# A change to a kernel

A Trainium2 kernel in Tile for eight cores. Each change is traced through the code before it is run; then its result is given, and at the end why.

## The inputs

From the reference program:

~~~python
kernel_name = 'mk_prb_d1_jaxref_r8_0e9f28'
_drawn_inputs = setup_float32
def setup_float32(seed: int=0):
    np.random.seed(seed)
    _w = jnp.asarray
    def _L0_attn_setup():
        import jax, jax.numpy as jnp
        import numpy as np
        N_EMBD = 128
        N_HEAD = 16
        HEAD_DIM = N_EMBD // N_HEAD
        LATENT_DIM = N_EMBD // 2
        B, T = (4, 256)
        key = jax.random.key(0)
        ks = jax.random.split(key, 5)
        def init(k, fan_in, fan_out):
            bound = 1.0 / np.sqrt(fan_in)
            return jax.random.uniform(k, (fan_in, fan_out), jnp.float32, -bound, bound)
        return {'x': jax.random.normal(ks[0], (B, T, N_EMBD), jnp.float32), 'Wc_down': init(ks[1], N_EMBD, LATENT_DIM), 'Wq_up': init(ks[2], LATENT_DIM, N_EMBD), 'Wkv_up': init(ks[3], LATENT_DIM, 2 * HEAD_DIM), 'Wc_proj': init(ks[4], N_EMBD, N_EMBD)}
    _L0_attn_in = _L0_attn_setup()
    def _L0_ffn_setup():
        import jax, jax.numpy as jnp
        import numpy as np
        B, S, D = (2, 256, 128)
        E, K, DFF = (8, 2, 4 * 128)
        EPS_GATE = 1e-08
        EPS_LN = 1e-05
        key = jax.random.key(0)
        ks = jax.random.split(key, 4)
        scaled = lambda k, shape, fan: jax.random.normal(k, shape, jnp.float32) / np.sqrt(fan).astype(np.float32)
        return {'x': jax.random.normal(ks[0], (B, S, D), jnp.float32), 'Wg': scaled(ks[1], (D, E), D), 'bg': jnp.zeros((E,), jnp.float32), 'W1': scaled(ks[2], (E, D, DFF), D), 'b1': jnp.zeros((E, DFF), jnp.float32), 'W2': scaled(ks[3], (E, DFF, D), DFF), 'b2': jnp.zeros((E, D), jnp.float32), 'gamma': jnp.ones((D,), jnp.float32), 'beta': jnp.zeros((D,), jnp.float32)}
    _L0_ffn_in = _L0_ffn_setup()
    _d = {'L0_attn_x': _L0_attn_in['x'], 'L0_attn_Wc_down': _L0_attn_in['Wc_down'], 'L0_attn_Wq_up': _L0_attn_in['Wq_up'], 'L0_attn_Wkv_up': _L0_attn_in['Wkv_up'], 'L0_attn_Wc_proj': _L0_attn_in['Wc_proj'], 'L0_ffn_Wg': _L0_ffn_in['Wg'], 'L0_ffn_bg': _L0_ffn_in['bg'], 'L0_ffn_W1': _L0_ffn_in['W1'], 'L0_ffn_b1': _L0_ffn_in['b1'], 'L0_ffn_W2': _L0_ffn_in['W2'], 'L0_ffn_b2': _L0_ffn_in['b2'], 'L0_ffn_gamma': _L0_ffn_in['gamma'], 'L0_ffn_beta': _L0_ffn_in['beta']}
    _x0 = _d['L0_attn_x']
    _d['L0_attn_x'] = jax.random.normal(jax.random.fold_in(jax.random.key(0), 1), (16, 512, 128), dtype=_x0.dtype)
    del _x0
    return _d
def setup_float32(seed=0):
    import zlib
    import numpy as np
    out = dict(_drawn_inputs(seed))
    spreads = {'L0_ffn_bg': (0.0, 0.435),
     'L0_ffn_b1': (0.0, 0.8),
     'L0_ffn_b2': (0.0, 0.605),
     'L0_ffn_gamma': (1.0, 0.6),
     'L0_ffn_beta': (0.0, 0.8)}
    factors = {'L0_attn_Wc_down': 3.915,
     'L0_attn_Wq_up': 8.0,
     'L0_attn_Wkv_up': 3.992,
     'L0_attn_Wc_proj': 3.981}
    for name, (base, spread) in spreads.items():
        noise = np.random.default_rng([zlib.crc32(name.encode()), seed]).standard_normal(out[name].shape)
        drawn = base * np.exp(spread * noise) if base else spread * noise
        out[name] = jnp.asarray(drawn.astype(out[name].dtype))
    for name, factor in factors.items():
        out[name] = (out[name] * factor).astype(out[name].dtype)
    return out
def setup_inputs():
    return {k: jnp.asarray(v).astype(jnp.bfloat16) for k, v in setup_float32(0).items()}
~~~

## The kernel

This version passes the check below. Parts that the changes do not touch are left out, as marked.

~~~python
import numpy as np
import ml_dtypes
import concourse.bass as bass
import concourse.tile as tile
from concourse import mybir
F32 = mybir.dt.float32
BF = mybir.dt.bfloat16
F16 = mybir.dt.float16
ACTF = mybir.ActivationFunctionType
ALU = mybir.AluOpType
AX = mybir.AxisListType
NB = 2
# ... lines 13 to 18 stand in the diff
MANUAL = {mybir.EngineType.PE, mybir.EngineType.Activation, mybir.EngineType.DVE}
def _consts(nc):
    ident = np.eye(128, dtype=np.float16)
    p = np.arange(128)
    r = np.arange(32)
    em = np.zeros((128, 4, 128), np.float32)
    for a in range(4):
# ... lines 26 to 36 stand in the diff
    wx = np.zeros((4, 8, 128), np.float32)
    for a in range(4):
        ind[a] = np.tile(t // 32 == a, 8)
        dm[p % 32 == 28 + a, :] = np.where(t // 32 > a, -BIG, 0.0)[None, :]
        wx[a, 0:2, p % 32 == 28 + a] = BIG
        for i in range(3):
            wx[a, 2 + 2 * i:4 + 2 * i, p % 32 == 24 + i] = -1.0
# ... lines 44 to 58 stand in the diff
            tc.psum_pool(name="ps", bufs=1) as ps:
        x_sb = ap.tile([128, NTB, 128], BF, name="x_sb")
        xv = x_d.rearrange("b (i p) c -> p (b i) c", p=128)
        for h in range(4):
            (nc.sync if h % 2 == 0 else nc.scalar).dma_start(out=x_sb[:, 2 * h:2 * h + 2, :], in_=xv[:, 2 * h:2 * h + 2, :])
# ... lines 64 to 70 stand in the diff
        nc.scalar.activation(out=warm[:], in_=warm[:], func=ACTF.Gelu)
        def load(name, shape, dt, src):
            t = wp.tile(shape, dt, name=name)
            nc.sync.dma_start(out=t[:], in_=src)
# ... lines 75 to 83 stand in the diff
        latT = ap.tile([68, NB, 512], F16, name="latT")
        nc.sync.dma_start(out=latT[64:68].rearrange("p b t -> p (b t)"), in_=d_ind[:, :])
        wall = wp.tile([68, 8, 4, 32], BF, name="wall")
        nc.gpsimd.memset(wall[0:64], 0.0)
        nc.sync.dma_start(out=wall[64:68].rearrange("p x j r -> p x (j r)"), in_=d_wx[:, :].rearrange("p (x r) -> p x r", x=8))
        wqv = wq[:].rearrange("p (j i d) -> p j i d", j=4, i=4)
        nc.gpsimd.tensor_copy(out=wall[0:64, 0, :, 0:24].rearrange("p j (i d) -> p j i d", i=3), in_=wqv[:, :, 0:3, :])
        nc.gpsimd.tensor_copy(out=wall[0:64, 1, :, 0:8], in_=wqv[:, :, 3, :])
# ... lines 92 to 108 stand in the diff
        m_all = ap.tile([128, NTB, 160], F16, name="m_all")
        nc.gpsimd.memset(m_all[:], 0.0)
        vaug = ap.tile([128, NTB, 16], F16, name="vaug")
        nc.gpsimd.memset(vaug[:], 1.0)
        with tc.manual_schedule(engines=MANUAL):
            def rstd_of(var_ap, n, tag):
                t = kp.tile([128, n], F32, tag="ve" + tag, name="ve" + tag)
                nc.vector.tensor_scalar(out=t[:], in0=var_ap, scalar1=1e-5, scalar2=None, op0=ALU.add)
                r = kp.tile([128, n], F32, tag="rs" + tag, name="rs" + tag)
                nc.gpsimd.tensor_tensor(out=r[:], in0=t[:], in1=pm[:, 14:15].broadcast_to([128, n]), op=ALU.pow)
                return r
            xn = ap.tile([128, NTB, 128], F16, name="xn")
            xT = ap.tile([128, NTB, 128], F16, name="xT")
            qx = ap.tile([128, 2, NB, 512], F16, name="qx")
            km = ap.tile([128, NB, 3, 512], F16, name="km")
            kd = ap.tile([128, NB, 3, 512], F16, name="kd")
            wav = wall[:].rearrange("p x j r -> p x (j r)")
            stats = []
            def big():
                return ps.tile([128, 2, 512], F32, tag="a", bufs=2, name="big")
            for b in range(NB):
                st = kp.tile([128, 4, 6], F32, tag="st")
                mv = kp.tile([128, 4, 2], F32, tag="mv")
                for i in range(4):
                    nc.vector.bn_stats(out=st[:, i, :], in_=x_sb[:, 4 * b + i, :])
                for i in range(4):
                    nc.vector.bn_aggr(out=mv[:, i, :], in_=st[:, i, :])
                stats.append((mv, rstd_of(mv[:, :, 1], 4, "x")))
            def xn_b(b):
                mv, rs = stats[b]
                tp = ps.tile([128, 4, 128], F16, tag="sm", bufs=1, name="tp")
                for i in range(4):
                    nc.vector.tensor_scalar(out=xn[:, 4 * b + i, :], in0=x_sb[:, 4 * b + i, :], scalar1=mv[:, i, 0:1],
                                            scalar2=rs[:, i:i + 1], op0=ALU.subtract, op1=ALU.mult)
                    nc.tensor.transpose(out=tp[:, i, :], in_=xn[:, 4 * b + i, :], identity=ident[:])
                nc.scalar.copy(out=xT[:, 4 * b:4 * b + 4, :], in_=tp[:])
            def lat_b(b):
                lp = ps.tile([64, 512], F32, tag="sm", bufs=1, name="lp")
# ... lines 147 to 157 left out
                vp = ps.tile([128, 4, 8], F32, tag="sm", bufs=1, name="vp")
# ... lines 159 to 176 left out
            b1h = ap.tile([32, 128], F16, name="b1h")
            b1T = ap.tile([128, 32], F32, name="b1T")
            def b1_job():
                nc.vector.tensor_copy(out=b1h[:], in_=b1r[:])
                b1p = ps.tile([128, 32], F16, tag="sm", bufs=1, name="b1p")
                nc.tensor.transpose(out=b1p[:], in_=b1h[:], identity=ident[0:32, 0:32])
                nc.vector.tensor_copy(out=b1T[:], in_=b1p[:])
# ... lines 184 to 186 left out
            ixf = ap.tile([128, NTB, 2], F32, name="ixf")
            pe8 = ap.tile([128, NTB, 8], F32, name="pe8")
            th = ap.tile([128, NTB, 8], F32, name="th")
            sm = ap.tile([128, NTB], F32, name="sm")
# ... lines 191 to 201 stand in the diff
                for t in range(NTB):
                    nc.tensor.matmul(gp[:, t, :], lhsT=xT[:, t, :], rhs=wg[:], start=(t == 0), stop=(t == NTB - 1),
                                     skip_group_check=True)
                nc.vector.tensor_tensor(out=lg[:], in0=gp[:], in1=bgb[:, None, :].broadcast_to([128, NTB, 8]), op=ALU.add)
            gate_steps.append(gate_0)
# ... lines 207 to 209 left out
            gate_steps.append(gate_1)
            def gate_2():
                nc.vector.tensor_copy(out=ixf[:], in_=ix8[:, :, 0:2])
            gate_steps.append(gate_2)
            def gate_3():
                nc.vector.tensor_tensor(out=pe8[:], in0=mx8[:], in1=mx8[:, :, 0:1].broadcast_to([128, NTB, 8]), op=ALU.subtract)
            gate_steps.append(gate_3)
            def gate_4():
                nc.scalar.activation(out=th[:], in_=pe8[:], func=ACTF.Tanh, scale=0.5)
            gate_steps.append(gate_4)
            def gate_5():
                nc.vector.tensor_scalar(out=pe8[:], in0=th[:], scalar1=-1.0, scalar2=1.0, op0=ALU.mult, op1=ALU.add)
            gate_steps.append(gate_5)
            def gate_6():
                nc.vector.reciprocal(out=pe8[:], in_=pe8[:])
            gate_steps.append(gate_6)
            def gate_7():
                nc.vector.scalar_tensor_tensor(out=pe8[:], in0=th[:], scalar=1.0, in1=pe8[:], op0=ALU.add, op1=ALU.mult)
            gate_steps.append(gate_7)
            def gate_8():
                nc.vector.tensor_reduce(out=sm[:], in_=pe8[:], axis=AX.X, op=ALU.add)
            gate_steps.append(gate_8)
            def gate_9():
                nc.vector.reciprocal(out=rsm[:], in_=sm[:])
            gate_steps.append(gate_9)
            def gate_10():
                nc.vector.tensor_tensor(out=w12[:], in0=pe8[:, :, 0:2], in1=rsm[:, :, None].broadcast_to([128, NTB, 2]), op=ALU.mult)
            gate_steps.append(gate_10)
            def gate_11():
                nc.vector.tensor_reduce(out=den[:], in_=w12[:], axis=AX.X, op=ALU.add)
            gate_steps.append(gate_11)
            def gate_12():
                nc.vector.tensor_scalar(out=den[:], in0=den[:], scalar1=1e-8, scalar2=None, op0=ALU.add)
            gate_steps.append(gate_12)
            def gate_13():
                nc.vector.reciprocal(out=den[:], in_=den[:])
            gate_steps.append(gate_13)
# ... lines 247 to 276 stand in the diff
            tq = proj(0, (0, 1))
            nc.scalar.copy(out=qx[:, :, 0, :], in_=tq[:])
            gate_0()
            gate_1()
            tk = proj(0, (2, 3))
            nc.vector.tensor_copy(out=kd[:, 0, 0, :], in_=tk[:, 1])
            nc.vector.tensor_copy(out=km[:, 0, 0, :], in_=tk[:, 0])
            lat_b(1)
            tk = proj(0, (4, 6))
            nc.scalar.copy(out=km[:, 0, 1:3, :], in_=tk[:])
# ... lines 287 to 327 stand in the diff
                    nc.vector.bn_stats(out=st[:, t, :], in_=acc[:, t, :])
                for t in range(NTB):
                    nc.vector.bn_aggr(out=mv[:, t, :], in_=st[:, t, :])
                rs = rstd_of(mv[:, :, 1], NTB, "f")
                for t in range(NTB):
                    nc.vector.tensor_scalar(out=acc[:, t, :], in0=acc[:, t, :], scalar1=mv[:, t, 0:1],
                                            scalar2=rs[:, t:t + 1], op0=ALU.subtract, op1=ALU.mult)
                nc.gpsimd.tensor_tensor(out=acc[:], in0=acc[:], in1=gam[:, None, :].broadcast_to([128, NTB, 128]), op=ALU.mult)
                nc.gpsimd.tensor_tensor(out=acc[:], in0=acc[:], in1=xb[:], op=ALU.add)
            osb = [ap.tile([128, NB, 128], BF, name=f"osb{n}") for n in range(NT)]
            every = [ap.tile([128, 8, NB, 128], BF, name=f"every{n}") for n in range(NT)]
            out_v = out.rearrange("(r b) (i p) c -> i p r b c", r=8, p=128)
            n_out = [0] * NT
            yT_all = ap.tile([128, NTB, 128], F16, name="yT_all")
# ... lines 342 to 345 left out
            def s1_parts(b, tb, i0, J0):
# ... lines 347 to 350 left out
                s1 = [ps.tile([128, 512], F32, tag="d", bufs=3, name="s1") for _ in range(2)]
                rr = [slice(32 * (J0 + j), 32 * (J0 + j) + 32) for j in range(2)]
# ... lines 353 to 390 left out
                mp = ps.tile([128, 2, 128], F16, tag="sm", bufs=1, name="mp")
# ... lines 392 to 396 left out
            def s2_parts(b, tb, sb, J0, q2, P):
# ... lines 398 to 414 left out
                def fin():
                    nc.scalar.activation(out=P[:, sb, 4 * J0:4 * J0 + 8, :].rearrange("p (j i) t -> p j i t", j=2), in_=ts, func=ACTF.Exp,
                                         scale=float(1.0 / np.sqrt(8.0)))
                return parts, fin
            def pv_job(b, tb, sb, P, ya):
                for h in range(16):
                    nc.tensor.matmul(ya[:, h, :], lhsT=P[:, sb, h, :], rhs=vaug[:, 4 * b + sb, 0:9],
                                     start=(sb == 0 and h == 0), stop=(sb == tb and h == 15), skip_group_check=True)
            def fin_a(b, tb, ya):
                rl = kp.tile([128, 16], F32, tag="rl", name="rl")
                nc.vector.reciprocal(out=rl[:], in_=ya[:, :, 8])
                yn = kp.tile([128, 16, 8], F16, tag="yn", name="yn")
                nc.vector.tensor_tensor(out=yn[:], in0=ya[:, :, 0:8], in1=rl[:, :, None].broadcast_to([128, 16, 8]), op=ALU.mult)
                return yn
            def fin_b(b, tb, yn):
                yt_p = ps.tile([128, 128], F16, tag="sm", bufs=1, name="yt_p")
                nc.tensor.transpose(out=yt_p[:], in_=yn[:].rearrange("p a b -> p (a b)"), identity=ident[:])
                nc.vector.tensor_copy(out=yT_all[:, 4 * b + tb, :], in_=yt_p[:])
            def out_job(g):
                op = ps.tile([128, 128], F32, tag="sm", bufs=1, name="op")
                nc.tensor.matmul(op[:], lhsT=yT_all[:, g, :], rhs=wpj[:], start=True, stop=True)
                b, tb = divmod(g, NT)
                nc.vector.tensor_tensor(out=osb[tb][:, b, :], in0=op[:], in1=acc[:, g, :], op=ALU.add)
                n_out[tb] += 1
                if n_out[tb] == NB:
                    cc.remote_dma_broadcast_einops(every[tb][:].rearrange("p r b c -> p r (b c)"), osb[tb][:].rearrange("p b c -> p (b c)"),
                                                   remote_sem=cc.sems[tb], repeat="R p f -> S p R f")
# ... lines 442 to 456 stand in the diff
                for n, (b, tb) in enumerate(steps):
                    for i0 in {3: (0, 3, 1, 2), 2: (0, 3, 1, 2), 1: (0, 2), 0: (0,)}[tb]:
                        for J0 in (0, 2):
# ... lines 460 to 468 stand in the diff
                pvq = list(range(len(steps)))
                fin_pending, outs_q = [], []
                mq = list(range(len(steps)))
                b1_parts = list(finish_b1_steps)
                sm_free = 0.0
                norm_at = None
                def use(pe, eng, durs, bufs, ready=0.0):
                    idx = sorted(range(len(bufs)), key=lambda i: bufs[i])[:len(durs)]
                    st = max(T["PE"], ready, bufs[idx[-1]])
                    T["PE"] = st + pe
                    for i, d in zip(idx, durs):
                        T[eng] = max(T[eng], T["PE"] + 0.1) + d
                        bufs[i] = T[eng] + 0.1
                    return T[eng]
                while s1q or hq or yq or s2q or pvq or fin_pending or outs_q or norm_at is None:
                    pe = T["PE"]
                    d1, d2 = sorted(D)[:2]
                    a1 = min(A)
                    cand = []
                    s2_ok = bool(s2q) and s2q[0][0] in q2_at and not hq and s2q[0][0] <= pvq[0] + 1
# ... lines 489 to 499 stand in the diff
                        cand.append((max(pe, s1_end[mq[0]], sm_free), -1.0, "m"))
                    if pvq and pvq[0] in ex_end:
                        cand.append((max(pe, ex_end[pvq[0]], sm_free), -2.0, "pv"))
                    if fin_pending:
# ... lines 504 to 511 stand in the diff
                        x1 = x2 = None
                        if s1q and s2_ok and max(d2, s2_at) <= max(pe, st) + 0.35:
                            x1, x2 = s1q[0], s2q[0]
                            if x1[2] == x2[2]:
                                if len(s2q) > 1 and s2q[1][:2] == x2[:2]:
                                    x2 = s2q[1]
                                elif len(s1q) > 1 and s1q[1][:2] == x1[:2]:
                                    x1 = s1q[1]
                        elif name == "s1":
# ... lines 521 to 524 left out
                        if x1:
                            b, tb = steps[x1[0]]
                            while b == 1 and b1_parts:
                                b1_parts.pop(0)()
                            parts.append(s1_parts(b, tb, x1[1], x1[2]))
                            s1q.remove(x1)
                        if x2:
                            n, sb, J0 = x2
                            b, tb = steps[n]
                            if n not in Ps:
                                Ps[n] = pp.tile([128, 4, 16, 128], BF, tag="P", name="P")
# ... lines 536 to 539 left out
                        if x1:
                            dd = 0.6 if steps[x1[0]][1] != 2 else 0.47
                            e = use(pt, "DVE", (dd, dd), D)
# ... lines 543 to 546 left out
                            if b1_parts and T["DVE"] > 2.0:
                                b1_parts.pop(0)()
                                T["PE"] += 0.5
                                T["DVE"] = max(T["DVE"], T["PE"]) + 1.0
                        if x2:
                            e = use(pt, "ACT", (0.92,), A, q2_at[x2[0]]) + 0.1
                            s2_left[x2[0]] -= 1
# ... lines 554 to 569 stand in the diff
                        q2s[n] = m_job(*steps[n])
                        T["PE"] = st + 0.2
                        T["DVE"] = max(T["DVE"], T["PE"] + 0.1) + 0.25
                        sm_free = q2_at[n] = T["DVE"] + 0.1
                    elif name == "pv":
                        n = pvq.pop(0)
                        b, tb = steps[n]
                        ya = ps.tile([128, 16, 9], F32, tag="sm", bufs=1, name="ya")
                        for sb in range(tb + 1):
                            pv_job(b, tb, sb, Ps[n], ya)
                        T["PE"] = st + 0.1 + 0.45 * (tb + 1)
                        yn = fin_a(b, tb, ya)
                        T["DVE"] = max(T["DVE"], T["PE"] + 0.1) + 0.45
                        sm_free = T["DVE"] + 0.1
                        fin_pending.append((T["DVE"] + 0.1, b, tb, yn))
                    elif name == "fin":
                        _, b, tb, yn = fin_pending.pop(0)
                        fin_b(b, tb, yn)
                        T["PE"] = st + 0.15
                        T["DVE"] = max(T["DVE"], T["PE"] + 0.1) + 0.2
                        sm_free = T["DVE"] + 0.1
                        outs_q.append((sm_free, 4 * b + tb))
                    elif name == "out":
                        _, g = outs_q.pop(0)
# ... lines 594 to 597 left out
            with tc.collective(replica_groups=[list(range(8))], shared_outs=[e[:] for e in every], sems=NT) as cc:
                nc.gpsimd.tensor_tensor(out=xb[:], in0=x_sb[:], in1=bet[:, None, :].broadcast_to([128, NTB, 128]), op=ALU.add)
                schedule()
~~~

## The check

Each version is built for the chip and then run in the instruction-level simulator with its race detector on. The run must end, and the outputs must be finite and agree with the reference within bounds. A version can fail by a data race, a semaphore race, a deadlock, NaN or inf, wrong values, a read of memory that it has not written, or a refusal by the build. The simulator fills memory that was never written with NaN and refuses most reads of bytes that still belong to an earlier tile. Tile gives a tile its slot at its first write; tiles of one tag take their slots in the order in which the code first writes them, while other ready work may be reordered; a deadlock over slots is found when the kernel is built.

## Change 1, to the kernel above

~~~diff
--- before.py
+++ after.py
@@ -13,6 +13,7 @@
 NT = 4
 NTB = NB * NT
 NE = 8
+NT256 = 15
 def input_shard_spec():
     return {"L0_attn_x": (("core_a", "core_b", "hbm"), None, None)}
 BIG = 59904.0
@@ -26,11 +27,16 @@
         em[p, a, 32 * a + p % 32] = 1.0
     tri1 = np.where(r[None, :] > (p % 32)[:, None], -1e30, 0.0)
     tri2 = np.where(r[None, :] < (p % 32)[:, None], -1e30, 0.0)
-    big = np.concatenate([em.reshape(128, -1), tri1, tri2], 1)
-    pm = np.zeros((128, 16), np.float32)
-    pm[:, 6:14] = np.arange(8)[None, :]
-    pm[:, 14] = -0.5
-    pm[:, 15] = np.e
+    pm = np.zeros((128, 112), np.float32)
+    pm[:, 0:8] = np.arange(8)
+    pm[:, 8] = -0.5
+    pm[:, 16:24] = 256.0 * np.arange(8)
+    pm[:, 24:88] = 256.0 * np.tril(np.ones((8, 8)), -1).reshape(1, 64)
+    pm[:, 88:112] = 256.0 * np.arange(24)
+    low = np.triu(np.ones((128, 128)), 1)
+    iota = np.tile(np.arange(NT256 * 8, dtype=np.float16), (128, 1))
+    tok = (p[:, None] + 128 * np.arange(8)[None, :]).astype(np.float16)
+    big = np.concatenate([em.reshape(128, -1), tri1, tri2, low], 1)
     t = np.arange(128)
     ind = np.zeros((4, 1024), np.float16)
     dm = np.zeros((128, 128), np.float16)
@@ -44,15 +50,16 @@
             for c in range(4):
                 if a > c:
                     wx[a, 3 + 2 * i, p % 32 == 28 + c] = -BIG
-    return (nc.inline_tensor(np.concatenate([ident, dm], 1), name="c_ih"),
+    return (nc.inline_tensor(np.concatenate([ident, dm, iota, tok], 1), name="c_ih"),
             nc.inline_tensor(big.astype(ml_dtypes.bfloat16), name="c_big"),
             nc.inline_tensor(pm, name="c_pm"),
             nc.inline_tensor(ind, name="c_ind"),
-            nc.inline_tensor(wx.astype(ml_dtypes.bfloat16).reshape(4, 1024), name="c_wx"))
+            nc.inline_tensor(wx.astype(ml_dtypes.bfloat16).reshape(4, 1024), name="c_wx"),
+            nc.inline_tensor(np.ones((1, 1024), np.float16), name="c_one"))
 def kernel(tc, ins, outs):
     nc = tc.nc
     out = outs[0]
-    d_ih, d_big, d_pm, d_ind, d_wx = _consts(nc)
+    d_ih, d_big, d_pm, d_ind, d_wx, d_one = _consts(nc)
     x_d = ins["L0_attn_x"]
     with tc.sbuf_pool(name="w", bufs=1) as wp, tc.sbuf_pool(name="act", bufs=1) as ap, \
             tc.sbuf_pool(name="work", bufs=3) as kp, tc.sbuf_pool(name="pp", bufs=2) as pp, \
@@ -64,7 +71,7 @@
         wz = wp.tile([128, 512], BF, name="wz")
         nc.vector.memset(wz[:], 0.0)
         wps = ps.tile([128, 512], F32, tag="sm", bufs=1, name="wps")
-        for i in range(10):
+        for i in range(12):
             nc.tensor.matmul(wps[:], lhsT=wz[:, 0:128], rhs=wz[:], start=True, stop=True)
         warm = wp.tile([128, 1], F32, name="warm")
         nc.vector.memset(warm[:], 0.0)
@@ -75,9 +82,9 @@
             return t
         def row_bc(name, n):
             return ins[name].rearrange("(o e) -> o e", o=1).broadcast_to([128, n])
-        pm = load("pm", [128, 16], F32, d_pm[:, :])
-        cih = load("cih", [128, 2, 128], F16, d_ih[:, :].rearrange("p (a b) -> p a b", a=2))
-        ident, dm = cih[:, 0], cih[:, 1]
+        pm = load("pm", [128, 112], F32, d_pm[:, :])
+        cih = load("cih", [128, 384], F16, d_ih[:, :])
+        ident, dm, iota, tok = cih[:, 0:128], cih[:, 128:256], cih[:, 256:376], cih[:, 376:384]
         wc = load("wc", [128, 64], BF, ins["L0_attn_Wc_down"][:, :])
         wkv = load("wkv", [64, 16], BF, ins["L0_attn_Wkv_up"][:, :])
         wq = load("wq", [64, 128], BF, ins["L0_attn_Wq_up"][:, :])
@@ -92,17 +99,27 @@
         for i in range(3):
             for v in range(2):
                 nc.gpsimd.tensor_copy(out=wall[0:64, 2 + 2 * i + v, :, 8 * i:8 * i + 8], in_=wkv[:, None, 0:8].broadcast_to([64, 4, 8]))
-        cbig = load("cbig", [128, 576], BF, d_big[:, :])
+        cbig = load("cbig", [128, 704], BF, d_big[:, :])
         em = cbig[:, 0:512].rearrange("p (a t) -> p a t", a=4)
-        tri1, tri2 = cbig[:, 512:544], cbig[:, 544:576]
-        b1r = load("b1r", [32, 128], BF, ins["L0_ffn_b1"].rearrange("e (k p) -> (e k) p", p=128))
+        tri1, tri2, low = cbig[:, 512:544], cbig[:, 544:576], cbig[:, 576:704]
         wg = load("wg", [128, 8], BF, ins["L0_ffn_Wg"][:, :])
         bgb = load("bgb", [128, 8], BF, row_bc("L0_ffn_bg", 8))
-        w1s, w2s = [], []
-        for q in range(4):
-            w1s.append(load(f"w1_{q}", [128, 2, 512], BF, ins["L0_ffn_W1"][2 * q:2 * q + 2].rearrange("e c f -> c e f")))
-            w2s.append(load(f"w2_{q}", [128, 2, 4, 128], BF, ins["L0_ffn_W2"][2 * q:2 * q + 2].rearrange("e (k p) c -> p e k c", p=128)))
+        w1 = wp.tile([128, NE, 512], BF, name="w1")
+        w1b = wp.tile([128, NE, 512], BF, name="w1b")
+        w1h = wp.tile([128, NE, 512], F16, name="w1h")
+        w2 = wp.tile([128, NE, 4, 128], BF, name="w2")
+        nc.gpsimd.memset(w1b[96:128], 0.0)
+        for q in range(2):
+            e4 = slice(4 * q, 4 * q + 4)
+            nc.sync.dma_start(out=w1[0:127, e4], in_=ins["L0_ffn_W1"][e4, 0:127].rearrange("e c f -> c e f"))
+            nc.sync.dma_start(out=w1[127:128, e4], in_=ins["L0_ffn_b1"][e4].rearrange("(o e) f -> o e f", o=1))
+            nc.sync.dma_start(out=w1b[0:127, e4], in_=ins["L0_ffn_W1"][e4, 127:128].rearrange("e o f -> o e f").broadcast_to([127, 4, 512]))
+        for q in range(2):
+            e4 = slice(4 * q, 4 * q + 4)
+            nc.sync.dma_start(out=w2[:, e4], in_=ins["L0_ffn_W2"][e4].rearrange("e (k p) c -> p e k c", p=128))
         b2 = load("b2", [8, 128], BF, ins["L0_ffn_b2"][:, :])
+        ones = wp.tile([128, 128], BF, name="ones")
+        nc.gpsimd.memset(ones[:], 1.0)
         wpj = load("wpj", [128, 128], BF, ins["L0_attn_Wc_proj"][:, :])
         gam = load("gam", [128, 128], BF, row_bc("L0_ffn_gamma", 128))
         bet = load("bet", [128, 128], BF, row_bc("L0_ffn_beta", 128))
@@ -191,11 +208,36 @@
             rsm = ap.tile([128, NTB], F32, name="rsm")
             w12 = ap.tile([128, NTB, 2], F32, name="w12")
             den = ap.tile([128, NTB], F32, name="den")
-            cw = ap.tile([128, NTB, 8], F32, name="cw")
-            oh = ap.tile([128, NTB, 8], F32, name="oh")
-            io8 = pm[:, None, 6:14].broadcast_to([128, NTB, 8])
-            cwh = ap.tile([128, NTB, 8], F16, name="cwh")
-            cwT = ap.tile([8, NTB, 128], F16, name="cwT")
+            U16 = mybir.dt.uint16
+            I32 = mybir.dt.int32
+            o12 = ap.tile([128, 2, NTB, 8], BF, name="o12")
+            mm = ap.tile([128, NTB, 8], BF, name="mm")
+            rks = ap.tile([128, NTB + 1, 8], F32, name="rks")
+            c64 = ap.tile([128, 8, 8], F32, name="c64")
+            tl = ap.tile([128, 8], F32, name="tl")
+            base = ap.tile([128, 8], F32, name="base")
+            cums = ap.tile([128, 8], F32, name="cums")
+            c24 = ap.tile([1, NT256, 8], F32, name="c24")
+            enf = ap.tile([1, NT256], F32, name="enf")
+            eni = ap.tile([1, NT256], I32, name="eni")
+            rb = ap.tile([128, NTB, 8], F32, name="rb")
+            pr = ap.tile([128, 2, NTB, 8], F32, name="pr")
+            pos = ap.tile([128, 16], F32, name="pos")
+            posi = ap.tile([128, 16], I32, name="posi")
+            hli = ap.tile([128, 3, 16], I32, name="hli")
+            hl = ap.tile([128, 3, 16], F16, name="hl")
+            oa = ap.tile([128, 16, 32], F16, name="oa")
+            ob = ap.tile([128, 16, 120], F16, name="ob")
+            tix = ap.tile([128, 240], U16, name="tix")
+            cix = ap.tile([128, 132], U16, name="cix")
+            nc.gpsimd.memset(cix[:], 0)
+            las = ap.tile([32, 120], F16, name="las")
+            selc = ap.tile([128, 8, 8, 16], F16, name="selc")
+            nc.gpsimd.tensor_copy(out=selc[:], in_=ident.rearrange("p (c r) -> p c r", c=8)[:, :, None, :].broadcast_to([128, 8, 8, 16]))
+            xg = ap.tile([128, NT256, 256], F16, name="xg")
+            ysl = ap.tile([128, NT256 + 1, 256], F16, name="ysl")
+            yg = ap.tile([128, 2064], F16, name="yg")
+            held = {}
             gate_steps = []
             def gate_0():
                 gp = ps.tile([128, NTB, 8], F32, tag="sm", bufs=1, name="gp")
@@ -247,30 +289,97 @@
             def gate_14():
                 nc.vector.tensor_tensor(out=w12[:], in0=w12[:], in1=den[:, :, None].broadcast_to([128, NTB, 2]), op=ALU.mult)
             gate_steps.append(gate_14)
-            def gate_15():
-                nc.vector.tensor_tensor(out=cw[:], in0=ixf[:, :, 0:1].broadcast_to([128, NTB, 8]), in1=io8, op=ALU.is_equal)
-            gate_steps.append(gate_15)
-            def gate_16():
-                nc.vector.tensor_tensor(out=cw[:], in0=cw[:], in1=w12[:, :, 0:1].broadcast_to([128, NTB, 8]), op=ALU.mult)
-            gate_steps.append(gate_16)
-            def gate_17():
-                nc.vector.tensor_tensor(out=oh[:], in0=ixf[:, :, 1:2].broadcast_to([128, NTB, 8]), in1=io8, op=ALU.is_equal)
-            gate_steps.append(gate_17)
-            def gate_18():
-                nc.vector.tensor_tensor(out=oh[:], in0=oh[:], in1=w12[:, :, 1:2].broadcast_to([128, NTB, 8]), op=ALU.mult)
-            gate_steps.append(gate_18)
-            def gate_19():
-                nc.vector.tensor_tensor(out=cw[:], in0=cw[:], in1=oh[:], op=ALU.add)
-            gate_steps.append(gate_19)
-            def gate_20():
-                nc.vector.tensor_copy(out=cwh[:], in_=cw[:])
-            gate_steps.append(gate_20)
-            def gate_21():
-                cwt_p = ps.tile([8, NTB, 128], F16, tag="sm", bufs=1, name="cwt_p")
+            def d_onehot():
+                nc.vector.tensor_tensor(out=o12[:], in0=ixf[:].rearrange("p g k -> p k g")[:, :, :, None].broadcast_to([128, 2, NTB, 8]),
+                                        in1=pm[:, None, None, 0:8].broadcast_to([128, 2, NTB, 8]), op=ALU.is_equal)
+            def d_m():
+                nc.vector.tensor_tensor(out=mm[:], in0=o12[:, 0], in1=o12[:, 1], op=ALU.add)
+            def d_rank():
+                rk = ps.tile([128, NTB + 1, 8], F32, tag="sm", bufs=1, name="rk")
+                for g in range(NTB):
+                    nc.tensor.matmul(rk[:, NTB, :], lhsT=ones[:], rhs=mm[:, g, :], start=(g == 0), stop=False, skip_group_check=True)
+                nc.tensor.matmul(rk[:, 0:NTB, :], lhsT=low, rhs=mm[:], start=False, stop=False, skip_group_check=True)
+                for g in range(NTB - 1):
+                    nc.tensor.matmul(rk[:, g + 1:NTB, :], lhsT=ones[:], rhs=mm[:, g:g + 1, :].broadcast_to([128, NTB - 1 - g, 8]),
+                                     start=False, stop=(g == NTB - 2), skip_group_check=True)
+                nc.vector.tensor_copy(out=rks[:], in_=rk[:])
+            def d_cmp():
+                nc.vector.tensor_tensor(out=c64[:], in0=rks[:, NTB, :, None].broadcast_to([128, 8, 8]), in1=pm[:, None, 16:24].broadcast_to([128, 8, 8]), op=ALU.is_gt)
+            def d_tiles():
+                nc.vector.tensor_reduce(out=tl[:], in_=c64[:], axis=AX.X, op=ALU.add)
+            def d_base0():
+                nc.vector.tensor_tensor(out=c64[:], in0=tl[:, None, :].broadcast_to([128, 8, 8]), in1=pm[:, 24:88].rearrange("p (a b) -> p a b", a=8), op=ALU.mult)
+            def d_base():
+                nc.vector.tensor_reduce(out=base[:], in_=c64[:], axis=AX.X, op=ALU.add)
+            def d_cums():
+                nc.vector.scalar_tensor_tensor(out=cums[:], in0=tl[:], scalar=256.0, in1=base[:], op0=ALU.mult, op1=ALU.add)
+            def d_rb():
+                nc.vector.tensor_tensor(out=rb[:], in0=rks[:, 0:NTB, :], in1=base[:, None, :].broadcast_to([128, NTB, 8]), op=ALU.add)
+            def d_pr():
+                nc.vector.tensor_tensor(out=pr[:], in0=o12[:], in1=rb[:, None].broadcast_to([128, 2, NTB, 8]), op=ALU.mult)
+            def d_pos():
+                nc.vector.tensor_reduce(out=pos[:], in_=pr[:].rearrange("p k g e -> p (k g) e"), axis=AX.X, op=ALU.add)
+            def d_posi():
+                nc.vector.tensor_copy(out=posi[:], in_=pos[:])
+            def d_hl():
+                nc.vector.tensor_scalar(out=hli[:, 0], in0=posi[:], scalar1=5, scalar2=None, op0=ALU.logical_shift_right)
+                nc.vector.tensor_scalar(out=hli[:, 1], in0=posi[:], scalar1=31, scalar2=None, op0=ALU.bitwise_and)
+                nc.vector.tensor_scalar(out=hli[:, 2], in0=posi[:], scalar1=4064, scalar2=None, op0=ALU.bitwise_and)
+            def d_hlf():
+                nc.vector.tensor_copy(out=hl[:], in_=hli[:])
+            def d_ob():
+                io = iota[:, None, :].broadcast_to([128, 8, 120])
+                nc.vector.tensor_tensor(out=ob[:, 8:16], in0=hl[:, 0, 8:16, None].broadcast_to([128, 8, 120]), in1=io, op=ALU.is_equal)
+                nc.vector.tensor_tensor(out=ob[:, 0:8], in0=hl[:, 0, 0:8, None].broadcast_to([128, 8, 120]), in1=io, op=ALU.is_equal)
+            def d_oa():
+                nc.vector.tensor_tensor(out=oa[:], in0=hl[:, 1, :, None].broadcast_to([128, 16, 32]), in1=iota[:, None, 0:32].broadcast_to([128, 16, 32]), op=ALU.is_equal)
+            def d_oat():
+                v = oa[:].rearrange("p (k g) r -> p k g r", k=2)
+                nc.vector.tensor_tensor(out=v, in0=v, in1=tok[:, None, :, None].broadcast_to([128, 2, 8, 32]), op=ALU.mult)
+            def d_list():
+                la = ps.tile([32, 120], F32, tag="sm", bufs=1, name="la")
+                for n in range(16):
+                    nc.tensor.matmul(la[:], lhsT=oa[:, n, :], rhs=ob[:, n, :], start=(n == 0), stop=(n == 15))
+                nc.vector.tensor_copy(out=las[:], in_=la[:])
+                lt = ps.tile([128, 2, 120], F32, tag="sm", bufs=1, name="lt")
+                for j in range(2):
+                    nc.tensor.matmul(lt[:, j, :], lhsT=selc[0:32, j].rearrange("p a b -> p (a b)"), rhs=las[:], start=(j == 0), stop=(j == 1), skip_group_check=True)
+                nc.vector.tensor_copy(out=tix[:].rearrange("p (h j) -> p j h", j=2), in_=lt[:])
+                nc.sync.dma_start(out=xT[127:128].rearrange("p a b -> p (a b)"), in_=d_one[:, :])
+                for c in range(4):
+                    nc.gpsimd.indirect_copy(xg[:].rearrange("p a b -> p (a b)")[:, 960 * c:960 * c + 960], xT[:].rearrange("p a b -> p (a b)"),
+                                            tix[:, 60 * c:60 * c + 60], i_know_this_is_slow=True)
+            def d_w1(q):
+                e4 = slice(4 * q, 4 * q + 4)
+                nc.vector.tensor_tensor(out=w1h[:, e4], in0=w1[:, e4], in1=w1b[:, e4], op=ALU.subtract)
+            def d_en():
+                nc.vector.tensor_tensor(out=c24[:], in0=cums[0:1, None, :].broadcast_to([1, NT256, 8]), in1=pm[0:1, 88:88 + NT256, None].broadcast_to([1, NT256, 8]), op=ALU.is_le)
+                nc.vector.tensor_reduce(out=enf[:], in_=c24[:], axis=AX.X, op=ALU.add)
+                nc.vector.tensor_scalar(out=eni[:], in0=enf[:], scalar1=7.0, scalar2=None, op0=ALU.min)
+            def d_cix():
+                ct = ps.tile([128, 8, 16], F32, tag="sm", bufs=1, name="ct")
+                for c in range(8):
+                    for v in (1, 2):
+                        nc.tensor.matmul(ct[:, c, :], lhsT=selc[:, c].rearrange("p a b -> p (a b)"), rhs=hl[:, v, :],
+                                         start=(c == 0 and v == 1), stop=(v == 2), skip_group_check=True)
+                nc.vector.tensor_copy(out=cix[:, 0:128].rearrange("p (n c) -> p c n", c=8), in_=ct[:])
+            cwf = ap.tile([128, 2, NTB, 8], F32, name="cwf")
+            cwh = ap.tile([128, NTB, 8], F16, name="cwh")
+            cwT = ap.tile([8, NTB, 128], F16, name="cwT")
+            def c_cw():
+                nc.vector.tensor_tensor(out=cwf[:], in0=o12[:], in1=w12[:].rearrange("p g k -> p k g")[:, :, :, None].broadcast_to([128, 2, NTB, 8]), op=ALU.mult)
+            def c_sum():
+                nc.vector.tensor_tensor(out=cwh[:], in0=cwf[:, 0], in1=cwf[:, 1], op=ALU.add)
+            def c_t():
+                cp = ps.tile([8, NTB, 128], F16, tag="sm", bufs=1, name="cp")
                 for t in range(NTB):
-                    nc.tensor.transpose(out=cwt_p[:, t, :], in_=cwh[:, t, :], identity=ident[:])
-                nc.vector.tensor_copy(out=cwT[:], in_=cwt_p[:])
-            gate_steps.append(gate_21)
+                    nc.tensor.transpose(out=cp[:, t, :], in_=cwh[:, t, :], identity=ident[:])
+                nc.scalar.copy(out=cwT[:], in_=cp[:])
+            gate_steps = [(gate_2, .1), (d_onehot, .2), (d_m, .15), (d_rank, .4), (d_cmp, .15), (d_tiles, .15), (d_base0, .15), (d_base, .15),
+                          (d_rb, .15), (d_pr, .2), (d_pos, .2), (d_posi, .1), (d_hl, .3), (d_hlf, .15), (d_ob, 2.2), (d_oa, .6), (d_oat, .6),
+                          (d_list, .5), (d_cums, .15), (d_en, .5), (lambda: d_w1(0), 2.2), (lambda: d_w1(1), 2.2)]
+            late_steps = [(d_cix, .3), (gate_3, .15), (gate_4, .1), (gate_5, .15), (gate_6, .5), (gate_7, .15), (gate_8, .15), (gate_9, .15), (gate_10, .15),
+                          (gate_11, .15), (gate_12, .15), (gate_13, .15), (gate_14, .15), (c_cw, .2), (c_sum, .15), (c_t, .1)]
             xn_b(0)
             lat_b(0)
             xn_b(1)
@@ -287,41 +396,52 @@
             for i in (1, 2):
                 kd_of(0, i)
             vproj(0)
-            b1_job()
-            gate_steps = gate_steps[2:]
             acc = ap.tile([128, NTB, 128], F32, name="acc")
-            hTs = {}
             xb = ap.tile([128, NTB, 128], F32, name="xb")
-            def ffn_h(e, k):
-                if k == 0:
-                    hTs[e] = kp.tile([128, 4, NB, 512], BF, tag="hT", bufs=4, name="hT")
-                hp = big()
-                for b in range(NB):
-                    nc.tensor.matmul(hp[:, b, :], lhsT=w1s[e // 2][:, e % 2, 128 * k:128 * k + 128], rhs=xT[:, 4 * b:4 * b + 4, :],
-                                     start=True, stop=True)
-                nc.scalar.activation(out=hTs[e][:, k], in_=hp[:], func=ACTF.Gelu, bias=b1T[:, 4 * e + k:4 * e + k + 1])
-            tms = {}
-            def ffn_y(e, h):
-                hT = hTs[e]
-                yp = ps.tile([128, NT, 128], F32, tag="d", bufs=3, name="yp")
-                for t in range(NT):
-                    for k in range(4):
-                        nc.tensor.matmul(yp[:, t, :], lhsT=hT[:, k, h, 128 * t:128 * t + 128], rhs=w2s[e // 2][:, e % 2, k, :],
-                                         start=(t == 0 and k == 0), stop=(t == NT - 1 and k == 3), skip_group_check=True)
-                g = slice(NT * h, NT * h + NT)
-                cwb = cw[:, g, e:e + 1].broadcast_to([128, NT, 128])
-                if e == 0:
-                    nc.vector.tensor_tensor(out=acc[:, g], in0=yp[:], in1=cwb, op=ALU.mult)
-                else:
-                    tm = kp.tile([128, NT, 128], F32, tag="tm", bufs=3, name="tm")
-                    nc.vector.tensor_tensor(out=tm[:], in0=yp[:], in1=cwb, op=ALU.mult)
-                    nc.gpsimd.tensor_tensor(out=acc[:, g], in0=acc[:, g], in1=tm[:], op=ALU.add)
+            t12 = ap.tile([128, 2, NTB, 128], F32, name="t12")
+            regs = []
+            def ffn_regs():
+                _, v = nc.values_load_multi_w_load_instructions(
+                    eni[0:1, 0:NT256], engines=[mybir.EngineType.PE], min_val=0, max_val=NE - 1,
+                    skip_runtime_bounds_check_because="a count of experts 0..8 clamped to 7 when it is written")
+                regs.extend(v)
+            def ffn_a(n):
+                hp = big().rearrange("p a b -> p (a b)")
+                for k in range(4):
+                    nc.tensor.matmul(hp[:, 256 * k:256 * k + 256], lhsT=w1h[:, bass.ds(regs[n], 1), 128 * k:128 * k + 128].rearrange("p a b -> p (a b)"),
+                                     rhs=xg[:, n, :], start=(k % 2 == 0), stop=(k % 2 == 1), skip_group_check=True)
+                hT = kp.tile([128, 4, 256], BF, tag="hT", bufs=4, name="hT")
+                nc.scalar.activation(out=hT[:].rearrange("p k t -> p (k t)"), in_=hp, func=ACTF.Gelu)
+                held[("h", n)] = hT
+            def ffn_b(n):
+                hT = held.pop(("h", n))
+                if n % 2 == 0:
+                    held["y"] = ps.tile([128, 2, 256], F32, tag="d", bufs=3, name="yp")
+                yp = held["y"]
+                for k in range(4):
+                    nc.tensor.matmul(yp[:, n % 2, :], lhsT=w2[:, bass.ds(regs[n], 1), k, :].rearrange("p a b -> p (a b)"), rhs=hT[:, k, :],
+                                     start=(n % 2 == 0 and k == 0), stop=(k == 3), skip_group_check=True)
+                if n % 2 == 1:
+                    nc.scalar.copy(out=ysl[:, n - 1:n + 1, :], in_=yp[:])
+                elif n == NT256 - 1:
+                    nc.scalar.copy(out=ysl[:, n, :], in_=yp[:, 0])
+            def ffn_gather():
+                for (c0, c1) in ((0, 48), (48, 96), (96, 129)):
+                    nc.gpsimd.indirect_copy(yg[:, 16 * c0:16 * c1], ysl[:].rearrange("p a b -> p (a b)"), cix[:, c0:c1], i_know_this_is_slow=True)
             def ffn_end():
+                yt = ps.tile([128, 2, NTB, 128], F16, tag="a", bufs=2, name="yt")
+                for k in range(2):
+                    for t in range(NTB):
+                        nc.tensor.transpose(out=yt[:, k, t, :], in_=yg[:, 1024 * k + 128 * t:1024 * k + 128 * t + 128], identity=ident[:])
                 bp = big().rearrange("p a (t c) -> p (a t) c", c=128)
                 for t in range(NTB):
-                    nc.tensor.matmul(bp[:, t, :], lhsT=cwT[:, t, :], rhs=b2[:], start=(t % 4 == 0), stop=(t % 4 == 3),
-                                     skip_group_check=True)
-                nc.vector.tensor_tensor(out=acc[:], in0=acc[:], in1=bp, op=ALU.add)
+                    nc.tensor.matmul(bp[:, t, :], lhsT=cwT[:, t, :], rhs=b2[:], start=(t % 4 == 0), stop=(t % 4 == 3), skip_group_check=True)
+                for t in range(NTB):
+                    nc.scalar.activation(out=t12[:, 0, t, :], in_=yt[:, 0, t, :], func=ACTF.Copy, scale=w12[:, t, 0:1])
+                nc.vector.tensor_tensor(out=t12[:, 1], in0=yt[:, 1], in1=w12[:, :, 1:2].broadcast_to([128, NTB, 128]), op=ALU.mult)
+                nc.vector.tensor_tensor(out=t12[:, 1], in0=t12[:, 1], in1=bp, op=ALU.add)
+                nc.gpsimd.tensor_tensor(out=acc[:], in0=t12[:, 0], in1=t12[:, 1], op=ALU.add)
+            def ffn_norm():
                 st = kp.tile([128, NTB, 6], F32, tag="st8", bufs=1)
                 mv = kp.tile([128, NTB, 2], F32, tag="mv8", bufs=1)
                 for t in range(NTB):
@@ -442,15 +562,24 @@
                     cc.wait_inc(cc.sems[tb], 16, acquire=[every[tb][:]])
                     for b in range(NB):
                         nc.sync.dma_start(out=out_v[tb, :, :, b], in_=every[tb][:, :, b])
-            gs = list(gate_steps)
+            gs, ls = list(gate_steps), list(late_steps)
             T = {"PE": 0.0, "ACT": 0.0, "DVE": 0.0}
             marks = {}
+            def step(q):
+                f, t = q.pop(0)
+                f()
+                T["DVE"] += t + 0.05
+                if f is d_list:
+                    T["PE"] = max(T["PE"], T["DVE"] - 0.8) + 1.2
+                    T["DVE"] = max(T["DVE"], T["PE"] + 0.7)
+                    marks["gather"] = T["DVE"] + 2.0
             def between():
                 if gs:
-                    gs.pop(0)()
-                    T["DVE"] += 0.15
+                    step(gs)
                     if not gs:
-                        marks["gate"] = T["DVE"] + 0.5
+                        ffn_regs()
+                elif ls:
+                    step(ls)
             def schedule():
                 steps = [(b, tb) for tb in (3, 2, 1, 0) for b in range(NB)]
                 s1q = []
@@ -460,9 +589,9 @@
                             s1q.append((n, i0, J0))
                 left = {n: sum(1 for q in s1q if q[0] == n) for n in range(len(steps))}
                 D, A = [0.0] * 3, [0.0] * 2
-                hq = [(e, k) for e in range(NE) for k in range(4)]
-                yq = [(e, h) for e in range(NE) for h in range(NB)]
+                hq, yq = list(range(NT256)), list(range(NT256))
                 h_end, s1_end, q2s, q2_at = {}, {}, {}, {}
+                yg_at = end_at = None
                 s2q = [(n, sb, J0) for n, (b, tb) in enumerate(steps) for sb in range(tb + 1) for J0 in (0, 2)]
                 s2_left = {n: 2 * (tb + 1) for n, (b, tb) in enumerate(steps)}
                 ex_end, Ps = {}, {}
@@ -489,11 +618,14 @@
                     s2_at = max(pe, a1, q2_at[s2q[0][0]]) if s2_ok else 0.0
                     if s1q:
                         cand.append((max(pe, d2), T["DVE"], "s1"))
-                    if hq and hq[0][0] <= yq[0][0] + 3:
-                        cand.append((max(pe, a1), T["ACT"], "h"))
-                    if yq and (yq[0][0], 3) in h_end and "gate" in marks:
-                        pass
-                        cand.append((max(pe, d1, h_end[(yq[0][0], 3)], marks["gate"]), T["DVE"] - 2.0, "y"))
+                    if hq and not gs and hq[0] <= yq[0] + 2:
+                        cand.append((max(pe, a1, marks["gather"] + 1.6 * (256 * hq[0] // 960)), T["ACT"], "h"))
+                    if yq and yq[0] in h_end:
+                        cand.append((max(pe, d1, h_end[yq[0]]), T["ACT"] - 1.0, "y"))
+                    if yg_at is not None and end_at is None:
+                        cand.append((max(pe, sorted(A)[1], yg_at), -1.0, "end"))
+                    if end_at is not None and norm_at is None:
+                        cand.append((max(pe, end_at), -1.0, "norm"))
                     if s2_ok:
                         cand.append((s2_at, T["ACT"], "s2"))
                     if mq and mq[0] in s1_end:
@@ -504,8 +636,6 @@
                         cand.append((max(pe, fin_pending[0][0], sm_free), -3.0, "fin"))
                     if outs_q and norm_at is not None:
                         cand.append((max(pe, outs_q[0][0], norm_at, sm_free), -3.0, "out"))
-                    if not yq and norm_at is None:
-                        cand.append((max(pe, a1), -1.0, "end"))
                     lo = min(c[0] for c in cand)
                     st, _, name = min((c for c in cand if c[0] <= lo + 0.15), key=lambda c: c[1])
                     if name in ("s1", "s2"):
@@ -554,16 +684,30 @@
                             if s2_left[x2[0]] == 0:
                                 ex_end[x2[0]] = e
                     elif name == "h":
-                        e, k = hq.pop(0)
-                        ffn_h(e, k)
-                        h_end[(e, k)] = use(0.65, "ACT", (1.0,), A)
+                        n = hq.pop(0)
+                        ffn_a(n)
+                        h_end[n] = use(0.75, "ACT", (1.0,), A) + 0.1
                     elif name == "y":
-                        e, h = yq.pop(0)
-                        ffn_y(e, h)
-                        use(1.3, "DVE", (0.6,), D, h_end[(e, 3)])
+                        n = yq.pop(0)
+                        ffn_b(n)
+                        T["PE"] = st + 0.75
+                        if n % 2 or not yq:
+                            use(0.0, "ACT", (0.5,), D)
+                        if not yq:
+                            while ls:
+                                between()
+                            ffn_gather()
+                            yg_at = T["ACT"] + 5.5
                     elif name == "end":
                         ffn_end()
-                        use(0.5, "DVE", (5.6,), A)
+                        T["PE"] = st + 2.0
+                        T["ACT"] = max(T["ACT"], T["PE"]) + 1.4
+                        T["DVE"] = max(T["DVE"], T["PE"]) + 2.4
+                        A[0] = A[1] = T["DVE"]
+                        end_at = T["DVE"] + 2.4
+                    elif name == "norm":
+                        ffn_norm()
+                        T["DVE"] = max(T["DVE"], end_at) + 6.0
                         norm_at = T["DVE"] + 4.6
                     elif name == "m":
                         n = mq.pop(0)
~~~

### Trace

1. Hunks in order.
- `NT256 = 15` is added.
- `_consts`: `pm` widens to 112 columns, `cih` to 384, `cbig` to 704, and `d_one` is new.
- Warm-up matmuls go from 10 to 12.
- Weights: `w1`, `w1b`, `w1h`, `w2`, `ones`; `b1r`, `w1s`, `w2s` go.
- Gate: routing tiles, `d_*` and `c_*` steps, PSUM tag "sm".
- FFN: `ffn_regs`, `ffn_a` (tag "a"), `ffn_b` (tag "d"), `ffn_gather`, `ffn_end`, `ffn_norm`.
- Scheduler: `step`, `between`, new queues and candidates.

2. Constants. `cih` is 128+128+120+8 = 384, with slices 0:128, 128:256, 256:376 and 376:384. `cbig` is 512+32+32+128 = 704. `pm` fills 0:8, 8, 16:24, 24:88 and 88:112. But `rstd_of` reads `pm[:, 14:15]` as the power. Does the moved -0.5 leave that read behind? The new table has `pm[:, 8] = -0.5`, and columns 9 to 15 are left 0 by `np.zeros`. The printed `rstd_of` has `in1=pm[:, 14:15].broadcast_to([128, n]), op=ALU.pow`, and no hunk alters it.

3. Follow that value. For b = 0 the call is `rstd_of(mv[:, :, 1], 4, "x")`: `t` is variance + 1e-5, and `r = t ** pm[:,14]`. The old table had `pm[:, 14] = -0.5`; the new has `pm[:, 14] = 0`. So `r = 1` for each token, and no NaN arises. `xn_b` then computes `(x - mean) * 1`, centred but not scaled. The input x is drawn from a normal distribution, so each token's deviation over 128 channels is near 1 with a spread of roughly 6 percent. A typical `xn` is therefore off by several percent.

4. The same function serves the last norm: `rs = rstd_of(mv[:, :, 1], NTB, "f")`, with `acc` as the MoE output plus bias. Its deviation is not near 1: `L0_ffn_b2` alone has spread 0.605 and is weighted by two gates, and the expert output adds to it per token. Without division by the deviation, `acc` times `gam` is off by tens of percent. Then `out_job` adds it into `osb`, which goes to the output. Is there any rewrite of `pm` column 14? `pm = load("pm", [128, 112], F32, d_pm[:, :])` is the only writer printed, and the diff's lines set nothing at 14. The value is finite and wrong.

5. Does the top-2 gate also shift? The scale of `xT` alters logits against `bgb`, so some tokens choose other experts. This adds to the error and stays finite.

6. Remaining places: the expert counts. 2048 assignments over 8 experts give at most 8 + 7 = 15 tiles of 256. `pos` stays at or below 3839, so `pos >> 5` is at most 119 and fits the 120 columns of `ob`.

7. Rank in PSUM. `rk[:, NTB, :]` at g=0 has start set, which clears the bank's bits; the `low` matmul finds clear bits and overwrites, and the later `ones` matmuls add to g+1:8. The Trainium skill's page "PSUM — Partial Sum Buffer" states exactly this per-column rule. The last trip g=6 writes `rk[:, 7:8, :]` from a [128,1,8] operand. Shapes agree.

8. Token list. `la[lo, hi]` sums one token number per slot, at most 1023, exact in fp16. `lt` with j=0,1 replicates row 16j+r to partition 16a+r, so `tix[p, 2h+j]` holds slot 32h+16j+r. Four copies of 60 columns cover 240 columns, 3840 outputs, all of `xg`. Empty slots hold token 0, a valid index.

9. Bias row. `xT[127:128]` is overwritten by ones after `gate_0` and both `lat_b` calls, so the printed readers come earlier and the dependency tracking orders them. Folding W1 row 127 needs only that channels sum to zero; centring alone gives that, so step 3 does not break it. `w1b[127]` comes from `memset(w1b[96:128], 0.0)`.

10. Slots. `yp` stays open from even n to odd n, taking one of three "d" slots; an `s1` pair takes the other two and is freed by DVE work emitted with it. Slots come from a free pool, so no cycle appears. `hq[0] <= yq[0] + 2` keeps three `hT` live of four. "a" holds `yt` and `bp`: 4096 bytes each, two banks each.

11. Gather. `ysl` has 16 tiles and n = 14 writes only `ysl[:, n, :]`, so tile 15 is never written while `indirect_copy` names `ysl[:]` whole. Are those bytes selected? `cix` holds positions up to 3839 and zeros in column 128, so no element of tile 15 is fetched. Whether naming the range counts as a read, the Trainium skill does not say. It is a possible fault only.

12. Registers. `eni` is clamped to 0..7 before the PE loads; `ffn_regs` runs when `gs` empties, ahead of any "h" candidate. Not all calls of `between()` are printed, so its pace is not judged. `b1_job` still names `b1r`, but its only printed call is removed.

13. Weighing. The certain fault is the power exponent: `pm[:, 14]` is 0 while `rstd_of` still reads column 14, which makes both normalisations skip their scale on every schedule. Values stay finite. The unwritten `ysl` tile is only possible. The forecast is that the run ends with finite outputs that miss the reference, unless a left-out line rewrites that column, for which nothing printed speaks.

Verdict before the run: it gives wrong values (chance of passing: 5 in 100).

### Result

The version read memory that it had not written, or went out of bounds.

~~~text
concourse.bass_interp.WorkerFailure: Worker process crashed during simulation: 1 (exit code 1), 2 (exit code 1), 3 (exit code 1), 4 (exit code 1), 5 (exit code 1), 6 (exit code 1), 7 (exit code 1), 8 (exit code 1)
Worker 1 raised RuntimeError: Attempt to read data for sbuf tensor ysl_260 (id: 76) accessed memory that's partially uninitialized
(The other workers' errors are in this exception's `raised`, and on stderr.)
~~~

## Trying a fix

Step 11 found it as possible: `ysl_260` is `ysl`, whose tile 15 stays unwritten, and the read counts as whole. A repair must write that tile. Column 14 of `pm`, the fault of steps 3 and 4, comes back too, with column 15 in case a left-out line reads it.

~~~diff
--- before.py
+++ after.py
@@ -30,5 +30,6 @@
     pm = np.zeros((128, 112), np.float32)
     pm[:, 0:8] = np.arange(8)
-    pm[:, 8] = -0.5
+    pm[:, 14] = -0.5
+    pm[:, 15] = np.e
     pm[:, 16:24] = 256.0 * np.arange(8)
     pm[:, 24:88] = 256.0 * np.tril(np.ones((8, 8)), -1).reshape(1, 64)
@@ -237,4 +238,5 @@
             xg = ap.tile([128, NT256, 256], F16, name="xg")
             ysl = ap.tile([128, NT256 + 1, 256], F16, name="ysl")
+            nc.gpsimd.memset(ysl[:, NT256, :], 0.0)
             yg = ap.tile([128, 2064], F16, name="yg")
             held = {}
~~~

Copies fill tiles 0 to 14 and the memset fills tile 15, so `ysl` is wholly written before the gather. Columns 14 and 15 lie between 0:8 and 16:24, so nothing is overwritten, and both norms divide by the deviation again. No tile grows. The remaining risk is a second fault in the second gather, `ffn_end` or the final order, which the crash hid; recounting the positions and shapes shows none. Chance of passing: 84 in 100.

The patched version passed the check.

The run confirms that the version passes with both edits together; neither was run alone, nor the patched version on a chip. The memset only quiets the check: no index fetches tile 15. The exponent edit does change values. It gives up no part of the change. "A repair must write that tile" is false: a source cut to `ysl[:, 0:NT256]` names only written tiles. Restoring column 15 guesses at left-out lines.

## Why change 1 failed

The deciding rule follows from the refusal together with the index count: the simulator judges the source operand of `indirect_copy` as a whole, not only the elements that the indices fetch. Before the change there was no gather over a tile with a spare part; `ffn_y` took each product straight from PSUM into `acc` or `tm`.

The expert tiles number at most (2048 + 8·255) // 256 = 15, so positions end at 3839, and the last index column stays 0. The indices name no unwritten element.

The second fault has its own rule: a constant that moves to another column has to move at each reader too. `rstd_of` was outside the diff and kept its old column, where the rebuilt table held 0.

The trace in hindsight. Step 11 found the place but left open whether naming the range counts as a read, and step 13 ranked it "only possible". The whole-tile operand, an unwritten tile and a check that refuses reads of unwritten memory were all printed. The read lies on every schedule and stops the run before any output is compared, so it precedes a finite value fault. The forecast that the run ends with finite outputs was therefore false.

Steps 2 and 3 are right that the exponent read by `rstd_of` had become 0. That this alone gives values out of bounds was not run, since the first simulation stopped earlier and the patched version mends both. The counts of step 6, and that of step 11 over the positions, hold.

To carry over. When a change adds an `indirect_copy` gather over a tile with a spare part, check that every element the source operand names has a writer, not only those the indices reach. Rank a refused read that stops the run above wrong values seen only at the end.
